# A change to a kernel

A Trainium2 kernel in raw Bass. Each change is traced through the code before it is run; then its result is given, and at the end why.

## The inputs

The reference program's inputs, by name, type and shape:

~~~text
L0_attn_x: float32 [8, 512, 256]
L0_attn_ln_w: float32 [256]
L0_attn_ln_b: float32 [256]
L0_attn_Wq: float32 [256, 256]
L0_attn_Wk: float32 [256, 256]
L0_attn_Wv: float32 [256, 512]
L0_attn_Wg: float32 [256, 512]
L0_attn_g_norm_w: float32 [128]
L0_attn_Wo: float32 [512, 256]
L0_ffn_wqkv: float32 [2, 256, 1536]
L0_ffn_q_scale: float32 [2, 64]
L0_ffn_k_scale: float32 [2, 64]
L0_ffn_wo: float32 [2, 512, 256]
L0_ffn_ln_g: float32 [2, 256]
L0_ffn_ln_b: float32 [2, 256]
L0_ffn_w1: float32 [2, 256, 1364]
L0_ffn_b1: float32 [2, 1364]
L0_ffn_w2: float32 [2, 682, 256]
L0_ffn_b2: float32 [2, 256]
L1_attn_W_DQ: float32 [256, 64]
L1_attn_W_UQ: float32 [64, 256]
L1_attn_W_QR: float32 [64, 128]
L1_attn_W_DKV: float32 [256, 64]
L1_attn_W_UK: float32 [64, 256]
L1_attn_W_UV: float32 [64, 256]
L1_attn_W_KR: float32 [256, 8]
L1_attn_W_O: float32 [256, 256]
L1_ffn_gate_w: float32 [256, 8]
L1_ffn_w1: float32 [8, 256, 1024]
L1_ffn_w2: float32 [8, 1024, 256]
~~~

## The kernel

This version passes the check below. Parts that the changes do not touch are left out, as marked.

~~~python
import concourse.bass as bass
from concourse import mybir
from contextlib import ExitStack
import numpy as np
F32 = mybir.dt.float32
BF16 = mybir.dt.bfloat16
I32 = mybir.dt.int32
ALU = mybir.AluOpType
ACT = mybir.ActivationFunctionType
AX = mybir.AxisListType
P = 128
B, T, D = 8, 512, 256
NT = T // P
DC = D // P
# ... lines 15 to 23 left out
LH, LDH, LDR, LAT = 16, 16, 8, 64
# ... lines 25 to 36 left out
def act_jobs(l):
# ... lines 38 to 55 left out
    if l == 1:
# ... lines 57 to 59 left out
        j += [("attnT", t) for t in range(NT)]
    return j
def dve_jobs(l):
    j = [("qk", t) for t in range(NT)]
# ... lines 64 to 78 left out
    else:
# ... lines 80 to 88 left out
        j += [("lo", t) for t in range(NT)]
    return j
TWO_BANKS = ("qkT", "S", "qk", "PT", "AT", "ro", "lat", "kr", "lq")
BANKS = 4
def ring(jobs):
    at, cols, firsts, before = 0, [], [], []
# ... lines 95 to 104 left out
def build(nc, I, O):
# ... lines 106 to 108 left out
    S = {
# ... lines 110 to 112 left out
        "s2": scratch("s2_s", [B, P, NT, D]),
# ... lines 114 to 120 left out
def block_layer(nc, I, l, x_d, S):
# ... lines 122 to 126 left out
    with ctx:
# ... lines 128 to 131 left out
        W = {}
        first = (("rWqk", [P, DC, 512]), ("rWv", [P, DC, RV]), ("rWg", [P, DC, RV]), ("rWo", [P, RH, D]),
                 ("rln", [P, 2, DC]), ("rgn", [P, 1]), ("rC", [P, NT, 8, 32]), ("rS", [P, NT, 8, 2, 32]))
        second = (("lWd", [P, 2, DC, LAT]), ("lWq", [LAT, 2, LG, P]), ("lWk", [LAT, LG, P]),
                  ("lWkr", [P, 2, DC, P]), ("lWv", [LAT, LH * LDH]), ("lWo", [P, DC, D]),
# ... lines 137 to 162 left out
        s_tm = sb("s_tm", [P, NT, D])
# ... lines 164 to 178 left out
        qk = view(NT * 1024).rearrange("p (t n) -> p t n", t=NT)
        qkT = view(8 * T).rearrange("p (c n) -> p c n", c=8)
        v_tm = view(NT * INNER).rearrange("p (t n) -> p t n", t=NT)
        sq = view(2 * 1024).rearrange("p (b n) -> p b n", b=2)
        rot = view(2 * 1024).rearrange("p (b n) -> p b n", b=2)
        prob = [qk[:, i, :] for i in range(3)]
        PT = [qk[:, 3, :], rot[:, 0, :]]
        oT = sq.rearrange("p b n -> p (b n)").rearrange("p (c n) -> p c n", c=4)
# ... lines 187 to 198 left out
        behind = at[0]
# ... lines 200 to 210 left out
            before = sb("before", [P, P])
# ... lines 212 to 220 left out
        attnT = zT
        s2 = s_tm
# ... lines 223 to 247 left out
        mmD = bsem("mmD")
        outD = bsem("outD")
# ... lines 250 to 255 left out
        ssq_rdy = bsem("ssq_rdy")
# ... lines 257 to 290 left out
        def _(sp):
# ... lines 292 to 304 left out
            def batch(b, following):
                if l:
                    sp.dma_start(x_tm[:], x_d[b]).then_inc(x_in, 16)
                    sp.dma_start(s_tm[:], S["s"][b]).then_inc(x_in, 16)
# ... lines 309 to 318 left out
                if l == 0:
# ... lines 320 to 322 left out
                    sp.dma_start(S["s"][b], s_tm[:]).then_inc(stores, 16)
                    sp.wait_ge(stores, 32)
                else:
# ... lines 326 to 328 left out
                    sp.wait_ge(outD, DJ["lo", NT - 1] + 1)
                    sp.dma_start(S["s2"][b], s2[:]).then_inc(stores, 16)
# ... lines 331 to 349 left out
        def _(pe):
# ... lines 351 to 358 left out
            def slotD(name):
                k = DJ[name]
                assert k == nd[0], (name, k, nd[0])
                nd[0] += 1
                if beforeD[k] > 0:
                    pe.wait_ge(outD, beforeD[k])
                return pD[:, colsD[k]]
# ... lines 366 to 370 left out
            def project(out, lhs, rhs, n):
                for c in range(n):
                    last = nc.tensor.matmul(out, lhs(c), rhs(c), start=(c == 0), stop=(c == n - 1))
                return last
            def tile_cols(t):
                return slice(t * P, (t + 1) * P)
            def shifted_lhs(t):
                return lambda c: curT[:, c, t * P + (1 - c):(t + 1) * P + (1 - c)]
            def latent_attention():
# ... lines 380 to 384 left out
                ps = slotD(("lat",))
                for i in range(2):
                    last = project(ps[0:LAT, i * T:(i + 1) * T], lambda c: W["lWd"][:, i, c, :], xT, DC)
                last.then_inc(mmD, 1)
                ps = slotD(("kr",))
                for i in range(2):
                    last = project(ps[:, i * T:(i + 1) * T], lambda c: W["lWkr"][:, i, c, :], xT, DC)
                last.then_inc(mmD, 1)
                ps = slotD(("rt",))
                for t in range(NT):
                    last = project(ps[:, t * E:(t + 1) * E], lambda c: curT[:, c, 1 + t * P:1 + (t + 1) * P], lambda c: W["gw"][:, c, :], DC)
                last.then_inc(mmD, 1)
                pe.wait_ge(outD, DJ["lat",] + 1)
                for t in range(NT):
                    ps = slotA(("lv", t))
                    nc.tensor.matmul(ps[:, 0:D], latT[0:LAT, 1, tile_cols(t)], W["lWv"][:], start=True, stop=True).then_inc(mmA, 1)
                for g in range(LG):
                    ps = slotD(("kc", g))
                    nc.tensor.matmul(ps[:, 0:T], W["lWk"][:, g, :], latT[0:LAT, 1, :], start=True, stop=True).then_inc(mmD, 1)
                for g in range(LG):
                    ps = slotD(("lq", g))
# ... lines 406 to 417 left out
                def by_token(g):
                    pe.wait_ge(outA, AJ["av", g] + 1)
                    ps = slotD(("aTM", g))
                    for t in range(NT):
                        last = nc.tensor.transpose(ps[:, t * P:(t + 1) * P], aT[:, g, tile_cols(t)], ident[:])
                    last.then_inc(mmD, 1)
                for g in range(LG):
                    pe.wait_ge(lq_rdy, g + 1)
                    for i in range(4):
                        def score(out, kt):
                            return nc.tensor.matmul(out, Kpad[:, g % 2, i, tile_cols(kt)], QT[:, g, kt * P:T], start=True, stop=True)
                        pe.wait_ge(kpad, 4 * g + i + 1)
                        ps = slotD(("sa", 4 * g + i))
                        score(ps[:, 0:512], 0).then_inc(mmD, 1)
                        ps = slotD(("sb", 4 * g + i))
                        score(ps[:, 0:384], 1)
                        score(ps[:, 384:512], 3).then_inc(mmD, 1)
                        ps = slotD(("sc", 4 * g + i))
                        score(ps[:, 0:256], 2).then_inc(mmD, 1)
                    if g == 1:
                        pe.wait_ge(chosen, 1)
                        ps = slotD(("rank",))
# ... lines 440 to 450 left out
                for t in range(NT):
                    transposes(("attnT", t), lambda c: attn[:, t, c * P:(c + 1) * P], DC)
                for t in range(NT):
                    pe.wait_ge(outA, AJ["attnT", t] + 1)
                    ps = slotD(("lo", t))
                    project(ps[:, 0:D], lambda c: attnT[:, c, tile_cols(t)], lambda c: W["lWo"][:, c, :], DC).then_inc(mmD, 1)
            def v_product(t):
                ps = slotA(("v", t))
                project(ps[:, 0:512], shifted_lhs(t), lambda c: W["wqkv"][:, c, 1024:1536], DC).then_inc(mmA, 1)
            pe.wait_ge(loaded, 16 * len(names) + 16)
            pe.wait_ge(const_v, 1)
            with pe.Fori(0, B):
# ... lines 463 to 467 left out
                for t in range(NT):
# ... lines 469 to 471 left out
                    ps = slotD(("qk", t))
                    project(ps[:, 0:512], shifted_lhs(t), lambda c: W["wqkv"][:, c, 0:512], DC)
                    project(ps[:, 512:1024], shifted_lhs(t), lambda c: W["wqkv"][:, c, 512:1024], DC).then_inc(mmD, 1)
# ... lines 475 to 480 left out
                for t in range(NT):
                    if l == 0:
                        zl = lambda c: zT[:, c, tile_cols(t)]
                        pe.wait_ge(outA, AJ["zaT", t] + 1)
                        ps = slotD(("rqk", t))
                        project(ps[:, 0:512], zl, lambda c: W["rWqk"][:, c, :], DC).then_inc(mmD, 1)
                        ps = slotA(("rv", t))
                        project(ps[:, 0:RV], zl, lambda c: W["rWv"][:, c, :], DC).then_inc(mmA, 1)
# ... lines 489 to 491 left out
                    transposes(("qkT", t), lambda c: qk[:, t, c * P:(c + 1) * P], 8)
                for u in range(2 * NT + 3):
                    if u < 2 * NT:
# ... lines 495 to 497 left out
                        lo = 0 if t else 1
                        for bank in range(2):
                            nc.tensor.matmul(ps[:, bank * 512:(bank + 1) * 512].rearrange("p (h k q) -> p h k q", h=2, k=2)[:, :, lo:2, :],
                                             identb[:], maskw[:, lo:2, :].unsqueeze(1).broadcast_to((P, 2, 2 - lo, P)), start=True, stop=False)
                        for i in range(4):
                            h = 4 * hh + i
                            r = slice(64 * (h % 2), 64 * (h % 2) + 64)
                            last = nc.tensor.matmul(ps[:, place(i) * 256 + lo * P:(place(i) + 1) * 256], qkT[r, h // 2, tile_cols(t)],
                                                    qkT[r, 4 + h // 2, (t - 1 + lo) * P:(t + 1) * P], start=False, stop=(i >= 2))
                        last.then_inc(mmA, 1)
                    if 2 <= u < 2 * NT + 2:
                        w = u - 2
                        pe.wait_ge(p_rdy, w + 1)
                        ps = slotD(("PT", w))
# ... lines 512 to 516 left out
                    if u >= 3:
# ... lines 518 to 520 left out
                        ps = slotD(("O", w))
                        lo = 0 if t else 1
                        for pr in range(2):
                            for k in range(lo, 2):
                                for i in (2 * pr, 2 * pr + 1):
                                    h = 4 * hh + i
                                    last = nc.tensor.matmul(ps[64 * (i % 2):64 * (i % 2) + 64, pr * P:(pr + 1) * P],
                                                            v_tm[:, t - 1 + k, h * DH:(h + 1) * DH],
                                                            PT[w % 2][:, (2 * place(i) + k) * P:(2 * place(i) + k + 1) * P],
                                                            start=(k == lo), stop=(k == 1))
# ... lines 531 to 534 left out
                for t in range(NT):
                    pe.wait_ge(outD, DJ["O", 2 * t + 1] + 1)
                    ps = slotD(("wo", t))
                    project(ps[:, 0:D], lambda c: oT[:, c, tile_cols(t)], lambda c: W["wo"][:, c, :], 4).then_inc(mmD, 1)
                if l == 0:
                    for t in range(NT):
                        pe.wait_ge(outA, AJ["rT", t] + 1)
                        ps = slotD(("AT", t))
                        for h in range(RH):
                            r = slice(64 * (h % 2), 64 * (h % 2) + 64)
                            last = nc.tensor.matmul(ps[:, (h % 2) * 512 + (h // 2) * P:(h % 2) * 512 + (h // 2 + 1) * P], rqkT[r, 2 + h // 2, tile_cols(t)],
                                                    rqkT[r, h // 2, tile_cols(t)], start=True, stop=True)
                        last.then_inc(mmD, 1)
                        if t < NT - 1:
                            ps = slotD(("st", t))
# ... lines 550 to 555 left out
                        project(ps[:, 0:RV], lambda c: zT[:, c, tile_cols(t)], lambda c: W["rWg"][:, c, :], DC).then_inc(mmA, 1)
                        pe.wait_ge(outD, DJ["AT", t] + 1)
                        ps = slotD(("ro", t))
                        for h in range(RH):
# ... lines 560 to 563 left out
                            if t:
                                last = nc.tensor.matmul(out, rqkT[r, h // 2, tile_cols(t)], rst[r, t, h // 2, :],
# ... lines 566 to 570 left out
                for c in range(NHC):
# ... lines 572 to 575 left out
                    project(ps[0:n, 0:T], lambda k: W["w1"][:, k, HID + c * HCH:HID + c * HCH + n], lambda k: zT[:, k, :], DC).then_inc(mmA, 1)
                    ps = slotD(("a", c))
                    project(ps[0:n, 0:T], lambda k: W["w1"][:, k, c * HCH:c * HCH + n], lambda k: zT[:, k, :], DC).then_inc(mmD, 1)
# ... lines 579 to 581 left out
                for t in range(NT):
                    if t == 0:
                        pe.wait_ge(outD, DJ["a", NHC - 1] + 1)
                    ps = slotD(("w2", t))
                    rows = [min(HCH, HSZ[c] + (c == NHC - 1)) for c in range(NHC)]
                    project(ps[:, 0:D], lambda c: hT[0:rows[c], c, tile_cols(t)], lambda c: W["w2"][0:rows[c], c, :], NHC).then_inc(mmD, 1)
                if l == 0:
                    for t in range(NT):
                        pe.wait_ge(outA, AJ["roT", t] + 1)
                        ps = slotD(("rout", t))
                        project(ps[:, 0:D], lambda c: roT[:, c, tile_cols(t)], lambda c: W["rWo"][:, c, :], RH).then_inc(mmD, 1)
# ... lines 593 to 598 left out
        def _(act):
            na = [0]
            def take(name):
                k = AJ[name]
                assert k == na[0], (name, k, na[0])
                na[0] += 1
                act.wait_ge(mmA, k + 1)
                return pA[:, colsA[k]]
# ... lines 607 to 615 left out
            def latent_attention():
# ... lines 617 to 645 left out
                for t in range(NT):
                    ps = take(("attnT", t))
                    nc.scalar.copy(attnT[:, :, t * P:(t + 1) * P], ps[:, 0:D].rearrange("p (c n) -> p c n", c=DC)).then_inc(outA, 1)
# ... lines 649 to 658 left out
            with act.Fori(0, B):
                by_channel(("curT" if l else "xT", 0), 0)
                for t in range(NT):
                    if t + 1 < NT:
                        by_channel(("curT" if l else "xT", t + 1), t + 1)
                    act.wait_ge(mmD, DJ["qk", t] + 1)
                    if t >= 2:
                        act.wait_ge(outD, DJ["qk", t - 2] + 1)
                    nc.scalar.activation(sq[:, t % 2, :], pD[:, colsD[DJ["qk", t]]], ACT.Square).then_inc(squares, 1)
# ... lines 668 to 680 left out
                for u in range(2 * NT):
# ... lines 682 to 685 left out
                    lo = 0 if u // 2 else P
                    for i in range(4):
                        last = nc.scalar.activation(prob[u % 3][:, i * 256 + lo:(i + 1) * 256], ps[:, i * 256 + lo:(i + 1) * 256], ACT.Exp,
# ... lines 689 to 691 left out
                    for i in range(4):
                        pi = prob[u % 3][:, i * 256 + lo:(i + 1) * 256]
# ... lines 694 to 724 left out
        def _(pool):
# ... lines 726 to 766 left out
            with pool.Fori(0, B) as b:
                for t in range(NT):
                    if l == 0 and t == 1:
                        norm_scale(0)
                    pool.wait_ge(ssq_rdy, t + 1)
                    nc.gpsimd.tensor_tensor(rinv[:, t, :], ssq[:, t, :], half[:], ALU.pow)
                    nc.gpsimd.tensor_tensor(qk[:, t, :], qk[:, t, :], rot[:, t % 2, :], ALU.add).then_inc(rinv_rdy, 1)
# ... lines 774 to 812 left out
        def _(dve):
            nd, ns, nln = [0], [0], [0]
            def take(name):
                k = DJ[name]
                assert k == nd[0], (name, k, nd[0])
                nd[0] += 1
                dve.wait_ge(mmD, k + 1)
                return pD[:, colsD[k]]
# ... lines 821 to 885 left out
            def gated_sum(t):
# ... lines 887 to 889 left out
                step(nc.vector.tensor_tensor(z[:, t, :], z[:, t, :], s_tm[:, t, :], ALU.mult))
# ... lines 891 to 893 left out
            def latent_attention(batch):
# ... lines 895 to 945 left out
                for t in range(NT):
                    ps = take(("lo", t))
                    nc.vector.tensor_copy(s2[:, t, :], ps[:, 0:D]).then_inc(outD, 1)
# ... lines 949 to 973 left out
            with dve.Fori(0, B) as b:
                for t in range(0 if l else NT):
                    ln_apply(t, [x_tm[:, t, :]], xn)
                def scale_qk(t):
                    dve.wait_ge(rinv_rdy, t + 1)
                    nc.vector.tensor_tensor(heads(qk[:, t, :], 16), heads(qk[:, t, :], 16), per_head(rinv[:, t, :], DH), ALU.mult).then_inc(qk_rdy, 1)
                for t in range(NT):
                    ps = take(("qk", t))
                    pv = ps[:].rearrange("p (a h d) -> p a h d", a=2, h=8)
                    o1 = qk[:, t, :].rearrange("p (a h d) -> p a h d", a=2, h=8)
# ... lines 984 to 991 left out
                    nc.vector.tensor_reduce(ssq[:, t, :], heads(sq[:, t % 2, :], 16), AX.X, ALU.add).then_inc(outD, 1)
                    dve.wait_ge(outD, DJ["qk", t] + 1)
                    nc.vector.tensor_scalar(ssq[:, t, :], ssq[:, t, :], 1e-24, None, ALU.max).then_inc(ssq_rdy, 1)
# ... lines 995 to 1020 left out
                for u in range(2 * NT + 3):
                    if u < 2 * NT:
                        dve.wait_ge(mmA, AJ["S", u] + 1)
                        lo = 0 if u // 2 else P
                        nc.vector.tensor_reduce(mx[:, u, :], heads(pA[:, colsA[AJ["S", u]]], 4)[:, :, lo:256], AX.X, ALU.max, negate=True).then_inc(mx_rdy, 1)
# ... lines 1026 to 1121 left out
                if l == 0:
                    for t in range(NT):
                        ps = take(("rout", t))
                        nc.vector.tensor_tensor(s_tm[:, t, :], ps[:, 0:D], xn[:, t, :], ALU.add).then_inc(outD, 1)
# ... lines 1126 to 1133 left out
PAIRS = LH // 2
# ... lines 1135 to 1138 left out
def latent_ring_a():
    j = []
    for b, here, ahead, behind in latent_stages():
# ... lines 1142 to 1145 left out
        if ahead:
            j += [("qk", b + 1, 0), ("v", b + 1, 0), ("qk", b + 1, 1), ("v", b + 1, 1)]
            j += [("qk", b + 1, 2), ("v", b + 1, 2), ("qk", b + 1, 3)]
# ... lines 1149 to 1154 left out
        for c in range(NHC):
# ... lines 1156 to 1161 left out
            if c == 2 and behind:
                j += [("attnT", b - 1, 0), ("attnT", b - 1, 1)]
# ... lines 1164 to 1179 left out
def latent_ring_d():
# ... lines 1181 to 1183 left out
    for b, here, ahead, behind in latent_stages():
# ... lines 1185 to 1187 left out
            j += head(b - 1, 3) + pair(b - 1, 4) + pair(b - 1, 5) + [("aTM", b - 1, 1)]
            j += pair(b - 1, 6) + pair(b - 1, 7) + [("aTM", b - 1, 2)]
        for c in range(NHC):
            if here:
# ... lines 1192 to 1199 stand in the diff
            if ahead and u >= 3:
# ... lines 1201 to 1206 stand in the diff
                j += head(b, 0)
            if here and u in (6, 8):
                j += head(b, u // 2 - 2)
            if here and 6 <= u < 10:
# ... lines 1211 to 1214 left out
WIDE = ("qkT", "S", "qk", "PT", "kr", "lq", "sc")
def shared_ring(jobs, by_act):
    at, cols, ends, number = 0, [], [], [0, 0]
    wait, done = [], {}
# ... lines 1219 to 1222 left out
        wait.append([max([e[2] for e in ends if e[0] <= at + n - 1 - BANKS and e[1] == i], default=0) for i in range(2)])
# ... lines 1224 to 1229 left out
def latent_layer(nc, I, x_d, S):
# ... lines 1231 to 1235 left out
    colsD, waitD, doneD = shared_ring(ring_d, ())
    ctx = ExitStack()
    with ctx:
# ... lines 1239 to 1242 left out
        W = {}
        layer = (("wqkv", [P, DC, 3 * INNER]), ("wo", [P, 4, D]), ("ln", [P, 2, DC]), ("w1", [P, DC, 2 * HID]),
                 ("b1", [HCH, 2, NHC]), ("w2", [HCH, NHC, D]), ("qks", [P, 2, 2, DH]))
        own = (("lWd", [P, DC, 2 * LAT]), ("lWqk", [P, 2, LG, P]), ("lWkr", [P, 2, DC, P]), ("lWo", [P, DC, D]),
# ... lines 1247 to 1261 left out
        s_tm = sb("s_tm", [P, NT, D])
# ... lines 1263 to 1265 left out
        qk = sb("qk", [P, NT, 1024])
        qkT = sb("qkT", [P, 8, T])
        v_tm = sb("v_tm", [P, NT, INNER])
        sq = sb("sq", [P, 2, 1024])
        rot = sb("rot", [P, 2, 1024])
        PT_even = sb("PT_even", [P, 1024])
# ... lines 1272 to 1279 left out
        prob = [qk[:, i, :] for i in range(3)]
        PT = [PT_even[:], rot[:, 0, :]]
        oT = sq[:].rearrange("p b n -> p (b n)").rearrange("p (c n) -> p c n", c=4)
        hB = z[:, :, P:D]
        up_space = Pl[:].rearrange("p a h n -> p (a h n)")
        last_slot = (SLOTS - 1) * 2 * 1280
        hT = [up_space[:, at:at + T] for at in [last_slot + c * T for c in range(4)] + [0, T]]
# ... lines 1287 to 1294 stand in the diff
        rs = sb("rs", [P, NT])
        ssq = sb("ssq", [P, NT, 16])
        rinv = sb("rinv", [P, NT, 16])
        mx = sb("mx", [P, 2 * NT, 4])
        rsum = sb("rsum", [P, 2 * NT, 4])
# ... lines 1300 to 1305 left out
        before = sb("before", [P, P])
# ... lines 1307 to 1325 left out
        s2_kept = sem("s2_kept")
        mmA = sem("mmA")
        mmD = sem("mmD")
        outA = sem("outA")
        outD = sem("outD")
# ... lines 1331 to 1333 left out
        ssq_rdy = sem("ssq_rdy")
# ... lines 1335 to 1359 left out
        def _(sp):
# ... lines 1361 to 1368 left out
            for b, here, ahead, behind in latent_stages():
                if here:
                    for t in range(NT):
                        sp.wait_ge(outD, doneD["wo", b, t // 2])
                        sp.dma_start(hB[1:P, t, :], cur[b % 2][0:P - 1, t, P:D]).then_inc(shifted[t], 16)
                        if t == 0:
# ... lines 1375 to 1395 stand in the diff
                sp.wait_ge(scattered[k], 16 * NT * B)
            sp.dma_start(S["count"], counts[:, 0, :]).then_inc(zero_in, 16)
            for e in range(E):
                end = sp.value_load(counts_i[0:1, e:e + 1], min_val=0, max_val=B * T)
                sp.dma_start(S["rows"][bass.ds(end + e * REG, P), :], zrows[:]).then_inc(zero_in, 16)
            sp.wait_ge(zero_in, 16 * (E + 2))
        @block.tensor
        def _(pe):
# ... lines 1404 to 1411 left out
            def slotD(*name):
                k = DJ[name]
                assert k == nd[0], (name, k, ring_d[nd[0]])
                nd[0] += 1
                if waitD[k][0] > 0:
                    pe.wait_ge(outD, waitD[k][0])
                return pD[:, colsD[k]]
            def project(out, lhs, rhs, n):
                for c in range(n):
                    last = nc.tensor.matmul(out, lhs(c), rhs(c), start=(c == 0), stop=(c == n - 1))
                return last
            def tile_cols(t):
                return slice(t * P, (t + 1) * P)
# ... lines 1425 to 1436 left out
            def qk_product(b, t):
                pe.wait_ge(outA, doneA["curT", b, t // 2])
                ps = slotA("qk", b, t)
                project(ps[:, 0:512], shifted_lhs(t), lambda c: W["wqkv"][:, c, 0:512], DC)
                project(ps[:, 512:1024], shifted_lhs(t), lambda c: W["wqkv"][:, c, 512:1024], DC).then_inc(mmA, 1)
            def v_product(b, t):
                ps = slotA("v", b, t)
                project(ps[:, 0:512], shifted_lhs(t), lambda c: W["wqkv"][:, c, 1024:1536], DC).then_inc(mmA, 1)
            def head_transposes(b, t):
                pe.wait_ge(qk_rdy, NT * b + t + 1)
                ps = slotA("qkT", b, t)
                for c in range(8):
                    last = nc.tensor.transpose(ps[:, c * P:(c + 1) * P], qk[:, t, c * P:(c + 1) * P], ident[:])
                last.then_inc(mmA, 1)
            def local_scores(b, u):
# ... lines 1452 to 1454 left out
                lo = 0 if t else 1
                for bank in range(2):
                    nc.tensor.matmul(ps[:, bank * 512:(bank + 1) * 512].rearrange("p (h k q) -> p h k q", h=2, k=2)[:, :, lo:2, :],
                                     identb[:], maskw[:, lo:2, :].unsqueeze(1).broadcast_to((P, 2, 2 - lo, P)), start=True, stop=False)
                for i in range(4):
                    h = 4 * hh + i
                    r = slice(64 * (h % 2), 64 * (h % 2) + 64)
                    last = nc.tensor.matmul(ps[:, place(i) * 256 + lo * P:(place(i) + 1) * 256], qkT[r, h // 2, tile_cols(t)],
                                            qkT[r, 4 + h // 2, (t - 1 + lo) * P:(t + 1) * P], start=False, stop=(i >= 2))
# ... lines 1464 to 1472 left out
            def local_values(b, w):
                t, hh = w // 2, w % 2
                pe.wait_ge(outA, doneA["PT", b, w])
                ps = slotD("O", b, w)
                lo = 0 if t else 1
                for pr in range(2):
                    for k in range(lo, 2):
                        for i in (2 * pr, 2 * pr + 1):
                            h = 4 * hh + i
                            last = nc.tensor.matmul(ps[64 * (i % 2):64 * (i % 2) + 64, pr * P:(pr + 1) * P],
                                                    v_tm[:, t - 1 + k, h * DH:(h + 1) * DH],
                                                    PT[w % 2][:, (2 * place(i) + k) * P:(2 * place(i) + k + 1) * P],
                                                    start=(k == lo), stop=(k == 1))
                last.then_inc(mmD, 1)
            def out_projection(b):
                for i in range(2):
                    pe.wait_ge(outD, doneD["O", b, 4 * i + 3])
                    ps = slotD("wo", b, i)
                    for k in range(2):
                        last = project(ps[:, k * D:(k + 1) * D], lambda c: oT[:, c, tile_cols(2 * i + k)], lambda c: W["wo"][:, c, :], 4)
                    last.then_inc(mmD, 1)
            def up_projection(b, c):
# ... lines 1495 to 1498 left out
                project(ps[0:n, 0:T], lambda k: W["w1"][:, k, HID + c * HCH:HID + c * HCH + n], lambda k: zT[:, k, :], DC).then_inc(mmA, 1)
                ps = slotD("a", b, c)
                project(ps[0:n, 0:T], lambda k: W["w1"][:, k, c * HCH:c * HCH + n], lambda k: zT[:, k, :], DC).then_inc(mmD, 1)
            def down_projection(b):
                rows = [min(HCH, HSZ[c] + (c == NHC - 1)) for c in range(NHC)]
                pe.wait_ge(outD, doneD["a", b, NHC - 1])
                for i in range(2):
                    ps = slotD("w2", b, i)
                    for k in range(2):
                        last = project(ps[:, k * D:(k + 1) * D], lambda c: hT[c][0:rows[c], tile_cols(2 * i + k)], lambda c: W["w2"][0:rows[c], c, :], NHC)
                    last.then_inc(mmD, 1)
            def latent_projections(b):
                pe.wait_ge(outA, doneA["x1T", b, 1])
                xT = lambda c: x1T[:, c, :]
                ps = slotD("lat", b)
                project(ps[:, 0:T], lambda c: W["lWd"][:, c, :], xT, DC).then_inc(mmD, 1)
                ps = slotD("kr", b)
                for i in range(2):
                    last = project(ps[:, i * T:(i + 1) * T], lambda c: W["lWkr"][:, i, c, :], xT, DC)
                last.then_inc(mmD, 1)
                ps = slotD("rt", b)
                for t in range(NT):
                    last = project(ps[:, t * E:(t + 1) * E], lambda c: x1T[:, c, tile_cols(t)], lambda c: W["gw"][:, c, :], DC)
                last.then_inc(mmD, 1)
            def latent_values_in(b):
                pe.wait_ge(outD, doneD["lat", b])
                for i in range(2):
                    ps = slotA("lv", b, i)
                    for k in range(2):
                        last = nc.tensor.matmul(ps[:, k * D:(k + 1) * D], latT[LAT:P, tile_cols(2 * i + k)],
                                                W["lWqk"][LAT:P, 1, 0:2, :].rearrange("p a n -> p (a n)"), start=True, stop=True)
                    last.then_inc(mmA, 1)
            def keys_queries(b, g):
                pe.wait_ge(outD, doneD["lat", b])
                ps = slotD("kc", b, g)
                pq = slotD("lq", b, g)
# ... lines 1535 to 1537 left out
            def latent_scores(b, w, rounds):
                g, pr = w // 2, w % 2
                pe.wait_ge(lq_rdy, LG * b + g + 1)
                for r in rounds:
                    ps = slotD("sc", b, w, r)
                    for kt, col in ROUNDS[r]:
                        for i in range(2):
                            rows = slice(64 * pr + 32 * i, 64 * pr + 32 * i + 32)
                            last = nc.tensor.matmul(ps[:, 512 * i + col:512 * i + col + T - kt * P], KT[rows, g % 2, tile_cols(kt)],
                                                    QT[rows, g % 2, kt * P:T], start=True, stop=True)
                    last.then_inc(mmD, 1)
            def latent_values(b, g):
                pe.wait_ge(masked, PAIRS * b + 2 * g + 2)
# ... lines 1551 to 1555 left out
                                                Pl[:, (2 * g + i // 2) % SLOTS, i % 2, off:off + T - kt * P], start=(kt == 0), stop=(kt == NT - 1))
                last.then_inc(mmA, 1)
            def by_token(b, g):
                pe.wait_ge(outA, doneA["av", b, g])
                ps = slotD("aTM", b, g)
# ... lines 1561 to 1573 stand in the diff
                for i, m in enumerate((before, ones)):
                    last = nc.tensor.matmul(ps[:, i * NT * E:(i + 1) * NT * E], m[:], rt[:, 3].rearrange("p t e -> p (t e)"), start=True, stop=True)
                last.then_inc(mmD, 1)
            pe.wait_ge(loaded, 16 * len(names))
            pe.wait_ge(const_v, 1)
            for b, here, ahead, behind in latent_stages():
# ... lines 1580 to 1612 left out
                for c in range(NHC):
# ... lines 1614 to 1620 left out
                        by_token(b - 1, 3)
                        ranks(b - 1)
                    if c == 2 and behind:
                        pe.wait_ge(outD, doneD["aTM", b - 1, 3])
                        for i in range(2):
# ... lines 1626 to 1633 stand in the diff
                    if ahead and u < 2 * NT:
                        local_scores(b + 1, u)
                    if here and 6 < u < 11:
                        latent_scores(b, u - 7, (2,))
                    if ahead and 2 <= u < 2 * NT + 2:
                        local_transposes(b + 1, u - 2)
                    if ahead and u >= 3:
# ... lines 1641 to 1646 stand in the diff
                            pair_transposes("x1T", b, i, lambda t, c: xn[:, t, c * P:(c + 1) * P])
                        latent_projections(b)
                    if here and u == 5:
                        latent_values_in(b)
                        keys_queries(b, 0)
# ... lines 1652 to 1660 left out
        def _(act):
# ... lines 1662 to 1669 left out
                return ps.rearrange("p (c n) -> p c n", c=DC)
            def pair_cols(i):
                return slice(2 * i * P, 2 * (i + 1) * P)
            def stream_in(b, i):
                ps = takeA("curT", b, i)
# ... lines 1675 to 1680 stand in the diff
                nc.scalar.activation(sq[:, t % 2, :], ps, ACT.Square).then_inc(outA, 1)
            def v_copy(b, t):
                ps = takeA("v", b, t)
                nc.scalar.copy(v_tm[:, t, :], ps).then_inc(outA, 1)
# ... lines 1685 to 1687 left out
            def local_exp(b, u):
# ... lines 1689 to 1694 left out
                lo = 0 if u // 2 else P
                for i in range(4):
                    last = nc.scalar.activation(prob[u % 3][:, i * 256 + lo:(i + 1) * 256], ps[:, i * 256 + lo:(i + 1) * 256], ACT.Exp,
# ... lines 1698 to 1714 left out
            def gelu(b, c):
                n = HSZ[c]
                ps = takeA("g", b, c)
                if b > 0 or c >= 2:
                    act.wait_ge(outD, doneD["a", b, c - 2] if c >= 2 else doneD["a", b - 1, NHC - 1])
                nc.scalar.activation(gl[c % 2][0:n], ps[0:n, 0:T], ACT.Gelu, bias=W["b1"][0:n, 1, c:c + 1]).then_inc(outA, 1)
            def final_silu(b):
                for t in range(NT):
                    act.wait_ge(outD, doneD["w2", b, t // 2])
# ... lines 1724 to 1730 left out
            def latent_exp(b, w):
                act.wait_ge(outD, doneD["sc", b, w, 2])
                ph = Pl[:, w % SLOTS].rearrange("p h n -> p (h n)")
                nc.scalar.activation(ph, ph, ACT.Exp, scale=1.0 / SQ24).then_inc(lexp, 1)
            def values_out(b, g):
                ps = takeA("av", b, g)
# ... lines 1737 to 1742 stand in the diff
                nc.scalar.activation(rt[:, 1], rt[:, 0], ACT.Exp).then_inc(r_exp, 1)
            act.wait_ge(const_p, 1)
            for b, here, ahead, behind in latent_stages():
                if ahead:
# ... lines 1747 to 1750 left out
                for t in range(NT):
                    if ahead:
                        qk_in(b + 1, t)
                    if behind and t == 3:
# ... lines 1755 to 1761 stand in the diff
                if b == 0:
                    act.wait_ge(loaded_rest, 16 * len(others))
# ... lines 1764 to 1769 stand in the diff
                    if c == 0 and ahead:
                        heads_in(b + 1, 1)
                    if c == 0 and behind:
                        values_out(b - 1, 3)
# ... lines 1774 to 1780 left out
                for u in range(2 * NT + 3):
# ... lines 1782 to 1785 left out
                    if here and 7 <= u:
                        latent_exp(b, u - 7)
# ... lines 1788 to 1799 left out
        def _(pool):
# ... lines 1801 to 1835 left out
            def rotary_sum(b, t):
                pool.wait_ge(rot_rdy, NT * b + t + 1)
                nc.gpsimd.tensor_tensor(qk[:, t, :], qk[:, t, :], rot[:, t % 2, :], ALU.add)
            def head_norms(b, t):
                pool.wait_ge(ssq_rdy, NT * b + t + 1)
                nc.gpsimd.tensor_tensor(rinv[:, t, :], ssq[:, t, :], half[:], ALU.pow).then_inc(rinv_rdy, 1)
            def scale_probabilities(b, u):
                pool.wait_ge(rrec_rdy, 2 * NT * b + u + 1)
                lo = 0 if u // 2 else P
                pi = prob[u % 3].rearrange("p (h n) -> p h n", h=4)[:, :, lo:256]
                nc.gpsimd.tensor_tensor(pi, pi, rrec[:, u, :].unsqueeze(2).broadcast_to((P, 4, 256 - lo)), ALU.mult).then_inc(p_rdy, 1)
            def query_sum(b, g):
                pool.wait_ge(outD, doneD["lq", b, g])
                nc.gpsimd.tensor_tensor(QT[:, g % 2, :], rm[:, 0, :], rm[:, 1, :], ALU.add).then_inc(lq_rdy, 1)
            def causal(b, w):
                pool.wait_ge(lexp, PAIRS * b + w + 1)
# ... lines 1852 to 1889 left out
        def _(dve):
            nd, ns = [0], [0]
            def take(*name):
                k = DJ[name]
                assert k == nd[0], (name, k, ring_d[nd[0]])
                nd[0] += 1
                dve.wait_ge(mmD, k + 1)
                return pD[:, colsD[k]]
# ... lines 1898 to 1919 left out
            def rotary_parts(b, t):
                o1 = qk[:, t, :].rearrange("p (a h d) -> p a h d", a=2, h=8)
# ... lines 1922 to 1930 left out
                dve.wait_ge(outA, doneA["qk", b, t])
                step(nc.vector.tensor_reduce(ssq[:, t, :], heads(sq[:, t % 2, :], 16), AX.X, ALU.add))
                nc.vector.tensor_tensor(ssq[:, t, :], ssq[:, t, :], tiny[:].broadcast_to((P, 16)), ALU.max).then_inc(ssq_rdy, 1)
            def scale_qk(b, t):
                dve.wait_ge(rinv_rdy, NT * b + t + 1)
                nc.vector.tensor_tensor(heads(qk[:, t, :], 16), heads(qk[:, t, :], 16), per_head(rinv[:, t, :], DH), ALU.mult).then_inc(qk_rdy, 1)
            def local_max(b, u):
                dve.wait_ge(mmA, AJ["S", b, u] + 1)
                lo = 0 if u // 2 else P
                nc.vector.tensor_reduce(mx[:, u, :], heads(pA[:, colsA[AJ["S", b, u]]], 4)[:, :, lo:256], AX.X, ALU.max, negate=True).then_inc(mx_rdy, 1)
# ... lines 1941 to 1974 left out
            def gated_sum(b, t):
# ... lines 1976 to 1978 left out
                step(nc.vector.tensor_tensor(z[:, t, :], z[:, t, :], s_tm[:, t, :], ALU.mult))
# ... lines 1980 to 1992 left out
            def shared_key(b):
# ... lines 1994 to 1998 left out
                dve.wait_ge(outD, doneD["kr", b])
# ... lines 2000 to 2015 left out
            def by_token(b, g):
                if g == 0:
                    dve.wait_ge(x1_kept, 16 * (b + 1))
                ps = take("aTM", b, g)
                pv = ps.rearrange("p (t h d) -> p t h d", t=NT, h=4)
                rg = rd[:, :, 4 * g:4 * g + 4]
# ... lines 2022 to 2031 stand in the diff
                step(nc.vector.tensor_reduce(rt1[:, 0], lg, AX.X, ALU.max))
                nc.vector.tensor_tensor(rt[:, 0], lg, wide(rt1[:, 0]), ALU.subtract).then_inc(outD, 1)
            def router_probabilities(b):
                dve.wait_ge(r_exp, b + 1)
# ... lines 2036 to 2053 left out
            def router_ranks(b):
# ... lines 2055 to 2060 left out
                dve.wait_ge(outD, doneD["rank", b])
# ... lines 2062 to 2082 left out
            for b, here, ahead, behind in latent_stages():
# ... lines 2084 to 2116 left out
                for c in range(NHC):
                    if here:
                        gate_up(b, c)
                    if c == 0 and ahead:
                        scale_qk(b + 1, 3)
                    if c == 1 and behind:
                        by_token(b - 1, 3)
# ... lines 2124 to 2131 stand in the diff
                    if ahead and u < 2 * NT:
                        local_max(b + 1, u)
                    if ahead and 1 <= u < 2 * NT + 1:
                        local_reciprocal(b + 1, u - 1)
                    if here and 6 < u < 11:
                        clipped(b, u - 7, (2,))
                    if ahead and u >= 3:
                        local_out(b + 1, u - 3)
                    if here and u == 1:
                        ffn_out(b, 0)
# ... lines 2142 to 2147 stand in the diff
                        ln_variances(var_x)
                    if here and u == 3:
                        tokens_apply(b)
                    if here and u == 4:
                        latent_in(b)
# ... lines 2153 to 2162 left out
def block_moe(nc, I, S, out_d):
    ctx = ExitStack()
    with ctx:
# ... lines 2166 to 2192 left out
        s2 = sb("s2", [P, B, NT * D])
# ... lines 2194 to 2196 left out
        py = [ctx.enter_context(nc.psum_tensor(f"m_py{i}", [P, 512], F32)) for i in range(2)]
# ... lines 2198 to 2226 left out
        def _(pool):
# ... lines 2228 to 2242 left out
            for b in range(B):
                pool.wait_ge(gated, b + 1)
                nc.gpsimd.tensor_tensor(x1[:, b, :], x1[:, b, :], s2[:, b, :], ALU.add).then_inc(total, 1)
        @block.sync
        def _(sp):
# ... lines 2248 to 2261 left out
            for u in range(NTILES):
                fetch(u)
                if u >= 8 and u % 4 == 0 and u // 4 - 2 < B:
                    b = u // 4 - 2
                    sp.dma_start(x1[:, b, :], S["x1"][b].rearrange("p t c -> p (t c)")).then_inc(kept_in, 16)
                    sp.dma_start(s2[:, b, :], S["s2"][b].rearrange("p t c -> p (t c)")).then_inc(kept_in, 16)
# ... lines 2268 to 2337 left out
        def _(dve):
# ... lines 2339 to 2372 left out
            for b in range(B + 1):
# ... lines 2374 to 2376 left out
                if b >= 1:
                    w = b - 1
                    dve.wait_ge(silu, w + 1)
                    nc.vector.tensor_tensor(s2[:, w, :], s2[:, w, :], acc[w % 2][:, 0].rearrange("p t c -> p (t c)"), ALU.mult).then_inc(gated, 1)
# ... lines 2381 to 2481 left out
~~~

## The check

Each version is built for the chip and then run in the instruction-level simulator with its race detector on. The run must end, and the outputs must be finite and agree with the reference within bounds. A version can fail by a data race, a semaphore race, a deadlock, NaN or inf, wrong values, a read of memory that it has not written, or a refusal by the build. The simulator fills memory that was never written with NaN and refuses most reads of bytes that still belong to an earlier tile.

## Change 1, to the kernel above

~~~diff
--- before.py
+++ after.py
@@ -1192,8 +1192,6 @@
                 j += [("a", b, c)]
             if c == 1 and behind:
                 j += [("aTM", b - 1, 3), ("rank", b - 1)]
-            if c == 3 and behind:
-                j += [("lo", b - 1, 0), ("lo", b - 1, 1)]
         for u in range(2 * NT + 3):
             if here and 6 < u < 11:
                 j += [("sc", b, u - 7, 2)]
@@ -1201,6 +1199,8 @@
                 j += [("O", b + 1, u - 3)]
             if here and u == 1:
                 j += [("w2", b, 0), ("w2", b, 1)]
+            if behind and u in (2, 3):
+                j += [("lo", b - 1, u - 2)]
             if here and u == 4:
                 j += [("lat", b), ("kr", b), ("rt", b)]
             if here and u == 5:
@@ -1287,8 +1287,8 @@
         gl = [up_space[:, at:at + T] for at in (last_slot + 4 * T, 2 * T)]
         attn = x_tm
         x1T = zT
-        attnT = PT_even[:].rearrange("p (c n) -> p c n", c=DC)
-        s2 = s_tm
+        attnT = sq[:, 1, :].rearrange("p (c n) -> p c n", c=DC)
+        s2 = qk[:, 3, :].rearrange("p (t c) -> p t c", t=NT)
         stat = sb("stat", [P, NT, 2, 6])
         mv = sb("mv", [P, NT, 2])
         ve = sb("ve", [P, NT])
@@ -1375,21 +1375,19 @@
                             sp.dma_start(hB[0:1, 0, :], I["zrow"]).then_inc(shifted[t], 16)
                         else:
                             sp.dma_start(hB[0:1, t, :], cur[b % 2][P - 1:P, t - 1, P:D]).then_inc(shifted[t], 16)
-                if behind:
-                    sp.wait_ge(outD, doneD["lo", b - 1, 1])
-                    sp.dma_start(S["s2"][b - 1], s2[:]).then_inc(s2_kept, 16)
                 if here:
                     if behind:
                         sp.wait_ge(mmA, AJ["attnT", b - 1, 1] + 1)
                     sp.dma_start(x_tm[:], x_d[b]).then_inc(xs_in, 16)
-                    if behind:
-                        sp.wait_ge(s2_kept, 16 * b)
                     sp.dma_start(s_tm[:], S["s"][b]).then_inc(xs_in, 16)
                     sp.wait_ge(fin_silu, NT * (b + 1))
                     if b + 2 < B:
                         sp.dma_start(cur[b % 2][:], S["cur"][b + 2]).then_inc(cur_in[b % 2], 16)
                     sp.wait_ge(x1_rdy, NT * (b + 1))
                     sp.dma_start(S["x1"][b], x_tm[:]).then_inc(x1_kept, 16)
+                if behind:
+                    sp.wait_ge(outD, doneD["lo", b - 1, 1])
+                    sp.dma_start(S["s2"][b - 1], s2).then_inc(s2_kept, 16)
             sp.wait_ge(x1_kept, 16 * B)
             sp.wait_ge(s2_kept, 16 * B)
             for k in range(TOPK):
@@ -1561,13 +1559,12 @@
                 for t in range(NT):
                     last = nc.tensor.transpose(ps[:, t * P:(t + 1) * P], aT[:, g % 2, tile_cols(t)], ident[:])
                 last.then_inc(mmD, 1)
-            def latent_output(b):
+            def latent_output(b, i):
                 pe.wait_ge(outA, doneA["attnT", b, 1])
-                for i in range(2):
-                    ps = slotD("lo", b, i)
-                    for k in range(2):
-                        last = project(ps[:, k * D:(k + 1) * D], lambda c: attnT[:, c, tile_cols(2 * i + k)], lambda c: W["lWo"][:, c, :], DC)
-                    last.then_inc(mmD, 1)
+                ps = slotD("lo", b, i)
+                for k in range(2):
+                    last = project(ps[:, k * D:(k + 1) * D], lambda c: attnT[:, c, tile_cols(2 * i + k)], lambda c: W["lWo"][:, c, :], DC)
+                last.then_inc(mmD, 1)
             def ranks(b):
                 pe.wait_ge(chosen, b + 1)
                 ps = slotD("rank", b)
@@ -1626,8 +1623,6 @@
                             pair_transposes("attnT", b - 1, i, lambda t, k: attn[:, t, k * P:(k + 1) * P])
                     if c == 3 and ahead:
                         head_transposes(b + 1, 2)
-                    if c == 3 and behind:
-                        latent_output(b - 1)
                     if c == 4 and ahead:
                         head_transposes(b + 1, 3)
                 for u in range(2 * NT + 3):
@@ -1641,6 +1636,8 @@
                         local_values(b + 1, u - 3)
                     if here and u == 1:
                         down_projection(b)
+                    if behind and u in (2, 3):
+                        latent_output(b - 1, u - 2)
                     if here and u == 4:
                         for i in range(2):
                             pe.wait_ge(norm_x, NT * b + 2 * i + 2)
@@ -1675,6 +1672,8 @@
                 nc.scalar.copy(curT[:, :, 1 + 2 * i * P:1 + 2 * (i + 1) * P], two_tiles(ps)).then_inc(outA, 1)
             def qk_in(b, t):
                 ps = takeA("qk", b, t)
+                if t == NT - 1 and b >= 3:
+                    act.wait_ge(s2_kept, 16 * (b - 2))
                 nc.scalar.copy(qk[:, t, :], ps).then_inc(raw_rdy, 1)
                 if b > 0 or t >= 2:
                     act.wait_ge(ssq_rdy, NT * b + t - 1)
@@ -1737,6 +1736,8 @@
                 nc.scalar.copy(aT[:, g % 2, :], ps).then_inc(outA, 1)
             def attn_in(b, i):
                 ps = takeA("attnT", b, i)
+                if i == 0 and b + 2 < B:
+                    act.wait_ge(ssq_rdy, NT * (b + 3))
                 nc.scalar.copy(attnT[:, :, pair_cols(i)], two_tiles(ps)).then_inc(outA, 1)
             def router_exp(b):
                 act.wait_ge(outD, doneD["rt", b])
@@ -1755,7 +1756,7 @@
                         values_out(b - 1, 2)
                     if ahead:
                         v_copy(b + 1, t)
-                    if behind:
+                    if behind and t < 3:
                         latent_exp(b - 1, 4 + t)
                 if ahead:
                     heads_in(b + 1, 0)
@@ -1764,6 +1765,8 @@
                 if here:
                     norm_in(b, 0)
                     norm_in(b, 1)
+                if behind:
+                    latent_exp(b - 1, PAIRS - 1)
                 for c in range(NHC):
                     if here:
                         gelu(b, c)
@@ -2022,10 +2025,9 @@
                 step(nc.vector.reciprocal(rg, pv[:, :, :, LDH]))
                 nc.vector.tensor_tensor(attn[:, :, 4 * g * LDH:4 * (g + 1) * LDH].rearrange("p t (h d) -> p t h d", h=4), pv[:, :, :, 0:LDH],
                                         rg.unsqueeze(3).broadcast_to((P, NT, 4, LDH)), ALU.mult).then_inc(outD, 1)
-            def latent_out(b):
-                for i in range(2):
-                    ps = take("lo", b, i)
-                    nc.vector.tensor_copy(s2[:, 2 * i:2 * i + 2, :], ps.rearrange("p (t c) -> p t c", t=2)).then_inc(outD, 1)
+            def latent_out(b, i):
+                ps = take("lo", b, i)
+                nc.vector.tensor_copy(s2[:, 2 * i:2 * i + 2, :], ps.rearrange("p (t c) -> p t c", t=2)).then_inc(outD, 1)
             def router_logits(b):
                 ps = take("rt", b)
                 lg = ps[:, 0:NT * E].rearrange("p (t e) -> p t e", t=NT)
@@ -2124,8 +2126,6 @@
                         router_ranks(b - 1)
                         router_rows(b - 1)
                         row_ends(b - 1, 0)
-                    if c == 3 and behind:
-                        latent_out(b - 1)
                     if c == 5 and behind:
                         row_ends(b - 1, 1)
                 for u in range(2 * NT + 3):
@@ -2142,6 +2142,8 @@
                         gated_sum(b, 0)
                         gated_sum(b, 1)
                         ffn_out(b, 1)
+                    if behind and u in (2, 3):
+                        latent_out(b - 1, u - 2)
                     if here and u == 2:
                         gated_sum(b, 2)
                         gated_sum(b, 3)
~~~

### Trace

1. The hunks, in order.
 - `latent_ring_d`: `("lo", b-1, 0/1)` leaves `c == 3`; one `lo` enters at each of `u` 2 and 3, after `O` and `w2`.
 - Aliases: `attnT` moves from `PT_even` to `sq[:, 1, :]`. `s2` moves from `s_tm` to `qk[:, 3, :]`, viewed as 4 x 256.
 - SP: the `S["s2"]` store moves to the end of the stage; the `s2_kept` wait before the `s_tm` load goes.
 - PE: `latent_output(b, i)` is split, called at `u` 2 and 3.
 - ACT `qk_in`: new wait on `s2_kept` for the last tile when `b >= 3`.
 - ACT `attn_in`: new wait on `ssq_rdy` when `i == 0 and b + 2 < B`.
 - ACT: `latent_exp(b-1, 7)` moves after `norm_in`.
 - DVE: `latent_out(b, i)` is split and moved to `u` 2 and 3.

2. Does the D ring still agree with its two users? At `u = 2` the ring holds `lo 0`. At `u = 3` it holds `O(b+1, 0)`, then `lo 1`. PE calls `local_values(b+1, u-3)`, `down_projection` at `u == 1`, then `latent_output(b-1, u-2)`. DVE calls `local_out(b+1, u-3)`, then the `ffn_out` calls, then `latent_out(b-1, u-2)`. The order of `O 0`, `lo 1` is the same in all three, so the `assert k == nd[0]` lines agree. `lo` uses 2 x 256 = 512 fp32 columns, one 2 KiB bank as before, and `shared_ring` recomputes its waits from the new list.

3. Shapes. `qk[:, 3, :]` has 1024 elements, equal to NT*D = 4*256. `sq[:, 1, :]` has 1024, equal to DC*T = 2*512. Both views fit, and nothing is allocated anew.

4. `attnT` on `sq[:, 1, :]`, first conflict: the squares. `qk_in(b, 3)` writes `sq[:, 1, :]` and DVE reduces it into `ssq`, ending in `ssq_rdy`. For `attn_in(b, 0)`, run in stage b+1, the batch ahead is b+2, whose fourth reduction brings `ssq_rdy` to NT*(b+2)+4 = NT*(b+3). That is the awaited number. For b = 0 it is 12, reached by batches 0, 1 and 2. For b = 6 and 7 there is no batch ahead and the wait is skipped. The last readers of `sq` there are the output projection matmuls of batch 7 for b = 6, and the `lo` matmuls of batch 6 for b = 7, both in stage 7. The `attnT` transposes come later on PE, and matmuls complete in program order, so `takeA("attnT", ...)` covers them.

5. Second conflict: `oT` is all of `sq`, and `attnT` covers its channels 2 and 3. Could `local_out` overwrite `attnT` before `lo 1` has read it? By `h = 4 * hh + i` and the `oT[:, c, ...]` reads, w = 0 (hh = 0) should fill channels 0 and 1; the writing line is left out. The write for w = 1 comes at `u = 4`, after DVE took `O(b+1, 1)`. PE issues that product after `latent_output(b-1, 1)` at `u = 3`, and `take` waits on an increment attached to the later matmul. So channels 2 and 3 are free by then. On this reading the schedule at `u` 2 and 3 fits exactly.

6. `s2` on `qk[:, 3, :]` in a stage with a batch ahead. In stage 1 batch 2 fills `qk[:, 3, :]`, is scaled by `scale_qk(b+1, 3)` at `c == 0`, and transposed by `head_transposes(b+1, 3)` at `c == 4`. DVE writes `s2` of batch 0 at `u = 2`, after `mmD` for `lo`, whose matmuls follow those transposes on PE. `prob` takes only tiles 0 to 2. These reads are ordered before the write.

7. The store against the next tile 3. The store of batch 0 is issued at the end of stage 1, after `doneD["lo", 0, 1]`. In stage 2, `qk_in(3, 3)` waits `s2_kept` at 16*(3-2) = 16, which is that store. In a middle trip, `qk_in(5, 3)` in stage 4 awaits 48, meaning batches 0 to 2, and batch 2 was stored in stage 3. The last call is `qk_in(7, 3)` in stage 6, awaiting 80, batches 0 to 4. DVE's next `s2` write in each of those stages follows through `rotary_parts`, so stores 0 to 4 are protected.

8. What protects stores 5 and 6? In stage 6, DVE writes `s2` of batch 5 and SP stores it. Stage 7 has b = 7 = B-1, with no batch 8 ahead, so there is no `qk_in` and none of its waits on `s2_kept`. At `u = 2` DVE runs `take("lo", 6, 0)` and `nc.vector.tensor_copy(s2[:, 0:2, :], ...)`, overwriting tile 3. `take` waits only on `mmD`. The PE side waits on `outA` for `attnT`, plus a slot wait on `outD`. `attn_in(6, 0)` has b+2 = 8, so even its new wait is off, and that wait is not on the store anyway.

9. Does some other DMA wait imply it? In stage 6 SP issues `S["x1"][6]` before `S["s2"][5]`. `by_token(6, 0)` in stage 6 awaits `x1_kept` at 16*7, the earlier of the two. The loads of `x_tm` and `s_tm` for batch 7 come later on the same queue, but the Trainium skill, on DMA bandwidth and descriptors, says that a later DMA's completion does not establish completion of an earlier one from the same issuer. The removed `sp.wait_ge(s2_kept, 16 * b)` used to carry this fact into the `s_tm` load.

10. Stage 8 is barer. In stage 7 SP issues the `x1` store of batch 7, then the store of `s2` batch 6. In stage 8 `here` is false, so no load or shift follows. `by_token(7, 0)` awaits `x1_kept` at 128, met by the earlier store. `latent_out(7, 0)` then writes `qk[:, 3, :]`, which the store of batch 6 reads. The printed waits on `s2_kept` are the one in `qk_in` and SP's final `16 * B`; neither orders the store of batch 6 before this write. SP's wait on `outD` orders the batch 6 write before its store, not the store before the batch 7 write.

11. Remaining places. The `s_tm` load without its old wait: SP first awaits `doneD["wo", b, ...]`, reached after DVE's `gated_sum` reads of the previous stage, and `s_tm` no longer holds `s2`. The moved `latent_exp` keeps the `lexp` order 4, 5, 6, 7. Its wait is on `sc` of batch b-1, taken earlier in the same stage, so it adds no cycle with the printed lines. The `s2_kept` wait in `qk_in(b, 3)` looks back to stage b-2, while that call runs in stage b-1; nothing printed makes the older store depend on it. No deadlock shows.

12. Weighing. The aliases hold in the steady state, but the only guard on the stored `s2` sits in `qk_in`, which stops at batch 7. The stores of batches 5 and 6 are then unordered against DVE's writes of batches 6 and 7. A late store would also carry wrong values, but the missing ordering exists on every schedule and is met first. The forecast is a data race on `qk[:, 3, :]` in the last stages.

Verdict before the run: it fails with a data race (chance of passing: 8 in 100).

### Result

The version failed with a data race.

~~~text
RaceCondition: Single-core race (core 0)
WRITE(L1_qk) without proper synchronization with prior op READ(L1_qk) that updates L1_s2_kept to 112, but this WRITE only waited on L1_s2_kept >= 96. The prior op is SDMA packets on HWDGE queue of SP (qSPDynamicHW) engines 0,1,2,3,4,5,6,7,8,9,10,11,12,13,14,15 (#225 on engine 0).
Prior Instruction I-1675 :  SP DMACopy wait:S[L1_outD]>=438 out=[dt.float32@s2_s_set+786432:[[1024, 128], [1, 1024]]] in=[dt.float32@L1_qk_set+3072:[[4096, 128], [1, 1024]]] queue=qSPDynamicHW mode=Copy oob_is_err=True cce_op=AluOpType.bypass single_packet=False ant_dge_precooked=True  update:S[L1_s2_kept]+=16
Current Instruction I-12768 : DVE TensorCopy wait:S[L1_mmD]>=479 out=[dt.float32@L1_qk_set+3072:[[4096, 128], [1, 512]]] in=[dt.float32@L1_pD_set+512:[[2048, 128], [1, 512]]]  update:S[L1_outD]++1
~~~

## Trying a fix

Step 10 found this fault. `L1_s2_kept` 112 is 16*7, the store of batch 6; DVE's TensorCopy for batch 7 was ordered only behind 96. `latent_out(b, 0)` itself must await 16*b, because `qk_in`, the change's only guard, stops at batch 7.

~~~diff
--- before.py
+++ after.py
@@ -2027,4 +2027,6 @@
                                         rg.unsqueeze(3).broadcast_to((P, NT, 4, LDH)), ALU.mult).then_inc(outD, 1)
             def latent_out(b, i):
+                if i == 0 and b > 0:
+                    dve.wait_ge(s2_kept, 16 * b)
                 ps = take("lo", b, i)
                 nc.vector.tensor_copy(s2[:, 2 * i:2 * i + 2, :], ps.rearrange("p (t c) -> p t c", t=2)).then_inc(outD, 1)
~~~

Before batch b is written, DVE now awaits the stores of batches 0 to b-1, 112 for batch 7. Store b-1 is issued in stage b and does not depend on stage b+1, so no cycle forms. Store b follows the copies through `outD`, so its increment comes after the wait. In earlier stages the wait repeats an order already present. A second fault near the end could still be hidden. Chance of passing: 90 in 100.

The patched version passed the check.

The patched version passed the check: it ended without a race or deadlock and its values stayed within bounds; it was not run on a chip. The wait cures the fault. The message shows it missing only for batch 7. For batches 1 to 5 the wait repeats the one in `qk_in`; for batch 6 the order that it repeats is inferred below. It takes back no part of the change. The word "must" in the try is too strong: a wait for 112 anywhere on DVE after its last batch 6 copy and before its first batch 7 copy would do.

## Why change 1 failed

The deciding rule is in the Trainium skill's page on DMA: only the full semaphore increment shows that a DMA is done. A write over a store's source has to come after that increment, or after something else that shows that the store has read its bytes.

Before the change `s2` lay in `s_tm`, and `sp.wait_ge(s2_kept, 16 * b)` asked for 112 in stage 7, before the load of batch 7.

A chip could store bytes of batch 7 as those of batch 6.

The trace in hindsight. Step 10 decided it. Step 12 is false where it says "The stores of batches 5 and 6 are then unordered": the message credits the batch 7 write with 96, which covers store 5, and the earlier write of batch 6 was not reported. Only store 6 is shown unordered. Step 8 holds as far as it goes: it lists waits that do not cover store 5 in stage 7 and leaves the DMA waits to step 9.

Step 9 dismissed those too broadly with "a later DMA's completion does not establish completion of an earlier one". A store's source needs only to have been read, and within one ring a later packet's write comes after an earlier packet's read. Nothing is ordered across engines, so this helps only where the later DMA uses every ring of the store. Likely the batch 7 loads, issued after store 5 on the same queue, carried that order to DVE through a left-out wait on `xs_in`. No load follows store 6.

Step 5 rested on a left-out write; the patched version passed with that alias.

To carry over. When a buffer awaiting a DMA store is moved to memory guarded by a wait inside the next batch's load, run the drain stages of the software pipeline, where that load no longer runs, and ask which wait still orders the next write after the last stores.
